# First full hand-synchronised kernel for the pre-norm graph-attention layer: node pass, edge pass with segmented scans, and cross-partition fix-up

A Trainium2 kernel in raw Bass, reviewed for correctness before it was run.

## The reference

~~~python
import numpy as np
import jax
import jax.numpy as jnp
def _softmax(x, axis=-1):
    return jax.nn.softmax(x, axis=axis)
def _gelu(x):
    return jax.nn.gelu(x, approximate=True)
def _silu(x):
    return jax.nn.silu(x)
def _sigmoid(x):
    return jax.nn.sigmoid(x)
def _layernorm(x, axis=-1, eps=1e-05):
    m = jnp.mean(x, axis=axis, keepdims=True)
    v = jnp.var(x, axis=axis, keepdims=True)
    return (x - m) / jnp.sqrt(v + eps)
def _scatter_add(tgt, idx, src, axis=0):
    return tgt.at[idx].add(src)
def _segment_sum(src, seg, n):
    return jax.ops.segment_sum(src, seg, n)
kernel_name = 'mk_gnn_preln_d1_gnn_r64_0b2905'
def setup_inputs(seed: int=0):
    np.random.seed(seed)
    _w = jnp.asarray
    def _rec_inputs():
        import jax
        import jax.numpy as jnp
        _gk = jax.random.key(seed)
        x = -0.000202 + 1 * jax.random.normal(jax.random.fold_in(_gk, 1), (100000, 64), jnp.float32)
        src = jax.random.randint(jax.random.fold_in(_gk, 2), (50000,), 0, 100000, jnp.int32)
        dst = jax.random.randint(jax.random.fold_in(_gk, 3), (50000,), 0, 100000, jnp.int32)
        _o = jnp.argsort(dst, stable=True)
        src = src[_o]
        dst = dst[_o]
        edge_attr_16 = 0.000196303 + 1.00016 * jax.random.normal(jax.random.fold_in(_gk, 11), (50000, 16), jnp.float32)
        return (x, src, dst, edge_attr_16)
    x, src, dst, edge_attr_16 = _rec_inputs()
    def _L0_gnn_setup():
        import jax, jax.numpy as jnp
        import numpy as np
        N, E = (100000, 25000)
        IN_DIM, OUT_DIM, EDGE_DIM, H = (64, 64, 16, 4)
        HD = OUT_DIM // H
        NEG_SLOPE = 0.2
        EPS_SOFTMAX = 1e-08
        EPS_LN = 1e-05
        key = jax.random.key(seed)
        ks = jax.random.split(key, 8)
        return {'x': jax.random.normal(ks[0], (N, IN_DIM), jnp.float32), 'edge_index': jax.random.randint(ks[1], (2, E), 0, N, jnp.int64 if jax.config.jax_enable_x64 else jnp.int32), 'edge_attr': jax.random.normal(ks[2], (E, EDGE_DIM), jnp.float32), 'W_node': jax.random.normal(ks[3], (IN_DIM, OUT_DIM), jnp.float32) / np.sqrt(IN_DIM), 'W_edge': jax.random.normal(ks[4], (EDGE_DIM, H), jnp.float32) / np.sqrt(EDGE_DIM), 'attn_src': jax.random.normal(ks[5], (H, HD), jnp.float32), 'attn_dst': jax.random.normal(ks[6], (H, HD), jnp.float32), 'ln_gamma': jnp.ones((OUT_DIM,), jnp.float32), 'ln_beta': jnp.zeros((OUT_DIM,), jnp.float32)}
    _L0_gnn_all = _L0_gnn_setup()
    _L0_gnn_in = {k: v for k, v in _L0_gnn_all.items() if k in ('W_node', 'W_edge', 'attn_src', 'attn_dst', 'ln_gamma', 'ln_beta')}
    del _L0_gnn_all
    return {'x': x, 'src': src, 'dst': dst, 'edge_attr_16': edge_attr_16, 'L0_gnn_W_node': _L0_gnn_in['W_node'], 'L0_gnn_W_edge': _L0_gnn_in['W_edge'], 'L0_gnn_attn_src': _L0_gnn_in['attn_src'], 'L0_gnn_attn_dst': _L0_gnn_in['attn_dst'], 'L0_gnn_ln_gamma': _L0_gnn_in['ln_gamma'], 'L0_gnn_ln_beta': _L0_gnn_in['ln_beta']}
def reference(x, src, dst, edge_attr_16, L0_gnn_W_node, L0_gnn_W_edge, L0_gnn_attn_src, L0_gnn_attn_dst, L0_gnn_ln_gamma, L0_gnn_ln_beta):
    import jax
    import jax.numpy as jnp
    def _L0_gnn_ref(x, edge_index, edge_attr, W_node, W_edge, attn_src, attn_dst, ln_gamma, ln_beta):
        import jax, jax.numpy as jnp
        import numpy as np
        N, E = (100000, 25000)
        IN_DIM, OUT_DIM, EDGE_DIM, H = (64, 64, 16, 4)
        HD = OUT_DIM // H
        NEG_SLOPE = 0.2
        EPS_SOFTMAX = 1e-08
        EPS_LN = 1e-05
        n = x.shape[0]
        src, dst = (edge_index[0], edge_index[1])
        h = (x @ W_node).reshape(n, H, HD)
        a_src_node = jnp.einsum('nhd,hd->nh', h, attn_src)
        a_dst_node = jnp.einsum('nhd,hd->nh', h, attn_dst)
        e_score = edge_attr @ W_edge
        attn = a_src_node[src] + a_dst_node[dst] + e_score
        attn = jnp.where(attn >= 0, attn, NEG_SLOPE * attn)
        attn_max = jnp.zeros((n, H), attn.dtype).at[dst].max(attn)
        attn = jnp.exp(attn - attn_max[dst])
        attn_sum = jnp.zeros((n, H), attn.dtype).at[dst].add(attn)
        attn = attn / (attn_sum[dst] + EPS_SOFTMAX)
        msg = h[src] * attn[:, :, None]
        out = jnp.zeros((n, H, HD), h.dtype).at[dst].add(msg).reshape(n, OUT_DIM)
        y = out + h.reshape(n, OUT_DIM)
        mu = jnp.mean(y, axis=-1, keepdims=True)
        var = jnp.mean((y - mu) ** 2, axis=-1, keepdims=True)
        return (y - mu) * jax.lax.rsqrt(var + EPS_LN) * ln_gamma + ln_beta
    edge_index = jnp.stack([src, dst])
    h = jnp.maximum(_layernorm(x, axis=-1), 0.0)
    x = x + _L0_gnn_ref(h, edge_index, edge_attr_16, L0_gnn_W_node, L0_gnn_W_edge, L0_gnn_attn_src, L0_gnn_attn_dst, L0_gnn_ln_gamma, L0_gnn_ln_beta)
    return x
_drawn_inputs = setup_inputs
def setup_inputs(seed=0):
    import zlib
    import numpy as np
    out = dict(_drawn_inputs(seed))
    spreads = {'L0_gnn_ln_gamma': (1.0, 0.2), 'L0_gnn_ln_beta': (0.0, 0.1)}
    factors = {'L0_gnn_attn_dst': 13.022, 'edge_attr_16': 2.869, 'L0_gnn_W_edge': 2.807}
    for name, (base, spread) in spreads.items():
        noise = np.random.default_rng([zlib.crc32(name.encode()), seed]).standard_normal(out[name].shape)
        drawn = base * np.exp(spread * noise) if base else spread * noise
        out[name] = jnp.asarray(drawn.astype(out[name].dtype))
    for name, factor in factors.items():
        out[name] = (out[name] * factor).astype(out[name].dtype)
    return out
~~~

## The kernel

A first version; none has passed the check yet.

The kernel computes the layer in two passes over five hand-synchronised engine streams. The first pass normalises and projects all node rows and stores their edge-free result, and it projects the gathered source rows and keeps them in SBUF. The second pass walks the sorted edges in chunks of 14 per partition, runs the segment softmax and message sum as running-max and decayed scans, and scatters each finished destination row over the stored one. Runs that cross partitions are closed by a last fix-up unit, which transposes per-partition ends, scans them along a line and scatters one row per partition. Scratch such as `relu`, `squares`, `xT` and `nodes` is reused as views to stay inside SBUF.

~~~python
import concourse.bass as bass
from concourse import mybir
from contextlib import ExitStack
OWN_CHUNK = 21
class Steps:
    def __init__(self, engine, sem):
        self.engine, self.sem, self.base, self.n = engine, sem, 0, 0
    def enter(self, step, per_step):
        self.before, self.per_step = self.base + self.n, per_step
        self.base, self.n = self.before + per_step * step, 0
    def leave(self, turns):
        assert self.n == self.per_step, (self.n, self.per_step)
        self.base, self.n = self.before + self.per_step * turns, 0
    def link(self, instruction):
        instruction.then_inc(self.sem, 1)
        self.n += 1
        self.engine.wait_ge(self.sem, self.base + self.n)
class Unit:
    def __init__(self, u, kind, idx, turn, slot, ring, half=0):
        self.u, self.kind, self.idx, self.turn = u, kind, idx, turn
        self.slot, self.ring, self.half = slot, ring, half
def gnn_layer_kernel(nc, x, src, dst, edge_attr, w_node, w_edge, attn_src, attn_dst, gamma, beta, out):
    f32, i32 = mybir.dt.float32, mybir.dt.int32
    ALU, ACT, AX = mybir.AluOpType, mybir.ActivationFunctionType, mybir.AxisListType
    P = 128
    N, F = x.shape
    E, ED = edge_attr.shape
    H = w_edge.shape[1]
    HD = F // H
    EPS_LN, EPS_SOFTMAX, NEG_SLOPE = 1e-5, 1e-8, 0.2
    U = 14
    EDGES = -(-E // (P * U)) * U
    CHUNKS = EDGES // U
    LAST_E = E - (P - 1) * EDGES
    ROWS = N // P // 2 * 2
    DC = 2 * U
    REST = ROWS - (CHUNKS - 1) * DC
    TAIL = N - P * ROWS
    PT = TAIL // 2
    assert CHUNKS % 2 == 0 and 0 < LAST_E <= EDGES and 0 < REST and REST + 2 <= DC and TAIL % 2 == 0
    UNITS = 3 * CHUNKS
    STEPS = CHUNKS // 2
    ROWS_A = 112
    NONE = float(1 << 20)
    SCORES = U * F
    SQUARES = SCORES + U * H
    G = F + H
    ctx = ExitStack()
    with ctx:
        def sb(name, shape, dt=f32):
            return ctx.enter_context(nc.sbuf_tensor(name, shape, dt))
        def sem(name):
            return ctx.enter_context(nc.semaphore(name))
        src_rows = sb("src_rows", [P, EDGES, F])
        src_score = sb("src_score", [P, EDGES, H])
        attr = sb("attr", [P, EDGES, ED])
        src_idx = sb("src_idx", [P, EDGES], i32)
        dst_int = sb("dst_int", [P, EDGES + 2], i32)
        dst_f = sb("dst_f", [P, EDGES + 2])
        continues = sb("continues", [P, EDGES])
        head = sb("head", [P, EDGES + 1])
        head_end = sb("head_end", [P, EDGES])
        gather_idx = sb("gather_idx", [P, EDGES], i32)
        scatter_idx = sb("scatter_idx", [P, EDGES], i32)
        flag = dst_int[:, 0:EDGES].bitcast(f32)
        fix_idx = sb("fix_idx", [P, 1], i32)
        fix_f = sb("fix_f", [P, 4])
        ident = sb("ident", [P, P])
        center = sb("center", [P, P])
        w_two = sb("w_two", [P, F])
        w_pair = sb("w_pair", [P, P])
        w_pair_centered = sb("w_pair_centered", [P, P])
        w_row = sb("w_row", [P, 4])
        score_w = sb("score_w", [P, 2, 2, H])
        ones_pair = sb("ones_pair", [P, 2])
        gamma_b = sb("gamma_b", [P, F])
        beta_b = sb("beta_b", [P, F])
        wedge_b = sb("wedge_b", [P, ED, H])
        idx_now = sb("idx_now", [P, 2, U], i32)
        out_idx_now = sb("out_idx_now", [P, 2, U], i32)
        gathered = sb("gathered", [P, 2, U, F])
        nodes = sb("nodes", [P, 2 * DC * F])
        nodes_v = nodes[:, :].rearrange("p (s j f) -> p s j f", s=2, f=F)
        done_rows = sb("done_rows", [P, 2, U, F])
        xT = sb("xT", [P, 2, U * F])
        squares = sb("squares", [P, 2, U * F])
        relu = sb("relu", [P, 2, U * F])
        attn_b = relu[:, 0, 0:2 * F].rearrange("p (n f) -> p n f", n=2)
        attn_w = relu[:, 1, 0:2 * F].rearrange("p (n f) -> p n f", n=2)
        work = sb("work", [P, 2, U * F])
        var = sb("var", [P, 2, U])
        part = sb("part", [P, 2, U])
        std = sb("std", [P, 2, U])
        rstd = sb("rstd", [P, 2, U])
        dscore = sb("dscore", [P, H, U])
        escore = sb("escore", [P, H, U])
        raw = sb("raw", [P, H, U])
        score = sb("score", [P, H, U + 1])
        cont4 = sb("cont4", [P, H, U + 1])
        peak = sb("peak", [P, H, U + 1])
        args = sb("args", [P, 2, H, U])
        exps = sb("exps", [P, 2, H, U])
        decay4 = sb("decay4", [P, H, U + 1])
        inv = sb("inv", [P, H, U])
        mean = sb("mean", [P, U])
        peak_t = sb("peak_t", [P, H, U])
        head_add = sb("head_add", [P, G + H])
        head_sum = sb("head_sum", [P, G])
        head_peak = sb("head_peak", [P, H])
        R = G * (U + 1)
        decay = nodes[:, 0:R].rearrange("p (g k) -> p g k", g=G)
        terms = nodes[:, R:2 * R].rearrange("p (g k) -> p g k", g=G)
        sums = nodes[:, 2 * R:3 * R].rearrange("p (g k) -> p g k", g=G)
        psT = ctx.enter_context(nc.psum_tensor("psT", [P, 1024], f32))
        psC = ctx.enter_context(nc.psum_tensor("psC", [P, 1024], f32))
        psH = [ctx.enter_context(nc.psum_tensor(f"psH{r}", [P, 1024], f32)) for r in range(2)]
        weights_in = sem("weights_in")
        src_in = sem("src_in")
        dst_in = sem("dst_in")
        attr_in = sem("attr_in")
        nodes_in = [sem(f"nodes_in{s}") for s in range(2)]
        rows_gathered = [sem(f"rows_gathered{s}") for s in range(2)]
        rows_stored = [sem(f"rows_stored{s}") for s in range(2)]
        rows_scattered = [sem(f"rows_scattered{s}") for s in range(2)]
        pads_set = sem("pads_set")
        idx_staged = sem("idx_staged")
        out_idx_staged = sem("out_idx_staged")
        pool_const = sem("pool_const")
        const_ready = sem("const_ready")
        flags_ready = sem("flags_ready")
        turned = sem("turned")
        turned_copied = sem("turned_copied")
        centered = sem("centered")
        relu_ready = sem("relu_ready")
        h_ready = sem("h_ready")
        h_free = sem("h_free")
        h_squared = sem("h_squared")
        var_ready = sem("var_ready")
        std_ready = sem("std_ready")
        rows_done = sem("rows_done")
        args_ready = sem("args_ready")
        exps_ready = sem("exps_ready")
        decay_ready = sem("decay_ready")
        decay_long = sem("decay_long")
        y_centered = sem("y_centered")
        y_squared = sem("y_squared")
        var2_ready = sem("var2_ready")
        std2_ready = sem("std2_ready")
        final_done = sem("final_done")
        dve_steps = sem("dve_steps")
        ends_ready = sem("ends_ready")
        ends_turned = sem("ends_turned")
        fix_args = sem("fix_args")
        fix_exps = sem("fix_exps")
        fix_args2 = sem("fix_args2")
        fix_exps2 = sem("fix_exps2")
        totals_ready = sem("totals_ready")
        totals_turned = sem("totals_turned")
        fix_gathered = sem("fix_gathered")
        fix_scattered = sem("fix_scattered")
        block = ctx.enter_context(nc.Block())
        PER_GATHER = 16 * U
        def unit1(s, i):
            if isinstance(s, int) and 6 * s + i >= UNITS:
                return unit2(0, 6 * s + i - UNITS)
            it, k = divmod(i, 3)
            return Unit(s * 6 + i, "node" if k else "src", s * 2 + it, s + it // 2, it % 2, i % 2, max(k - 1, 0))
        def unit2(s, j):
            return Unit(s * 2 + (UNITS + j), "dst", s * 2 + j, s + j // 2, j % 2, j % 2)
        FIX = unit2(0, CHUNKS)
        def partition_rows(dram, width):
            return dram[0:(P - 1) * EDGES].rearrange("(p k) -> p k", p=P - 1) if width == 1 else \
                dram[0:(P - 1) * EDGES, :].rearrange("(p k) d -> p k d", p=P - 1)
        x_main = x[0:P * ROWS, :].rearrange("(p j) f -> p (j f)", j=ROWS)
        x_tail = x[P * ROWS:N, :].rearrange("(p j) f -> p (j f)", j=2)
        out_main = out[0:P * ROWS, :].rearrange("(p j) f -> p (j f)", j=ROWS)
        out_tail = out[P * ROWS:N, :].rearrange("(p j) f -> p (j f)", j=2)
        ends = relu[:, :, :].rearrange("p r c -> p (r c)")[:, 0:5 * G].rearrange("p (n g) -> p n g", n=5)
        ends_t = squares[0:G, :, :].rearrange("p r c -> p (r c)")[:, 0:5 * P].rearrange("p (n q) -> p n q", n=5)
        line = xT[0:G, :, :].rearrange("p r c -> p (r c)")[:, 0:12 * (P + 1)].rearrange("p (n q) -> p n q", n=12)
        totals = line[:, 11, 0:P]
        def ends_ps(n):
            return psT[0:G, n * P:(n + 1) * P] if n < 4 else psT[0:G, 512:512 + P]
        @block.sync
        def _(sp):
            def edge_parts(tile, dram, width, done):
                full = partition_rows(dram, width)
                sp.dma_start(tile[0:ROWS_A], full[0:ROWS_A]).then_inc(done, 16)
                sp.dma_start(tile[ROWS_A:P - 1], full[ROWS_A:P - 1]).then_inc(done, 16)
                last = dram[(P - 1) * EDGES:E] if width == 1 else dram[(P - 1) * EDGES:E, :]
                sp.dma_start(tile[P - 1:P, 0:LAST_E], last.unsqueeze(0)).then_inc(done, 16)
            def load_nodes(u):
                at = u.idx * (DC * F)
                sp.dma_start(nodes[:, u.slot * DC * F:(u.slot + 1) * DC * F],
                             x_main[:, bass.ds(at, DC * F)]).then_inc(nodes_in[u.slot], 16)
            sp.wait_ge(pads_set, 3)
            edge_parts(src_idx[:, :], src, 1, src_in)
            for u in (unit1(0, 0), unit1(0, 3)):
                load_nodes(u)
            sp.dma_start(w_two[0:F, :], w_node).then_inc(weights_in, 16)
            sp.dma_start(w_two[F:P, :], w_node).then_inc(weights_in, 16)
            for n, a in enumerate((attn_src, attn_dst)):
                sp.dma_start(attn_b[:, n, :], a.rearrange("h d -> (h d)").partition_broadcast(P)).then_inc(weights_in, 16)
            sp.dma_start(gamma_b[:, :], gamma.partition_broadcast(P)).then_inc(weights_in, 16)
            sp.dma_start(beta_b[:, :], beta.partition_broadcast(P)).then_inc(weights_in, 16)
            sp.dma_start(wedge_b[:, :, :].rearrange("p d h -> p (d h)"),
                         w_edge.rearrange("d h -> (d h)").partition_broadcast(P)).then_inc(weights_in, 16)
            edge_parts(dst_int[:, 1:EDGES + 1], dst, 1, dst_in)
            for to, at in ((dst_int[1:P, 0:1], EDGES - 1), (dst_int[0:P - 1, EDGES + 1:EDGES + 2], EDGES)):
                step = dst[at:at + (P - 2) * EDGES + 1:EDGES]
                sp.dma_start(to, step.unsqueeze(1), allow_slow_non_contiguous=True).then_inc(dst_in, 16)
            edge_parts(attr[:, :, :], edge_attr, ED, attr_in)
            def store(u):
                sp.wait_ge(rows_done, u.idx + 1)
                sp.dma_start(out_main[:, bass.ds(u.idx * (DC * F), DC * F)],
                             nodes[:, u.slot * DC * F:(u.slot + 1) * DC * F]).then_inc(rows_stored[u.slot], 16)
                sp.wait_ge(rows_stored[u.slot], 16 * (u.turn + 1))
            with sp.Fori(0, STEPS - 2) as s:
                for i in (0, 3):
                    store(unit1(s, i))
                    load_nodes(unit1(s, i + 6))
            for t in range(2 * STEPS - 4, 2 * STEPS - 1):
                store(unit1(0, 3 * t))
                if t + 2 < CHUNKS - 1:
                    load_nodes(unit1(0, 3 * (t + 2)))
                elif t + 2 == CHUNKS - 1:
                    base = DC * F
                    sp.dma_start(nodes[:, base:base + REST * F],
                                 x_main[:, (t + 2) * DC * F:ROWS * F]).then_inc(nodes_in[1], 16)
                    sp.dma_start(nodes[0:PT, base + REST * F:base + (REST + 2) * F], x_tail).then_inc(nodes_in[1], 16)
            sp.wait_ge(rows_done, CHUNKS)
            sp.dma_start(out_main[:, (CHUNKS - 1) * DC * F:ROWS * F],
                         nodes[:, DC * F:(DC + REST) * F]).then_inc(rows_stored[1], 16)
            sp.dma_start(out_tail, nodes[0:PT, (DC + REST) * F:(DC + REST + 2) * F])\
                .then_inc(rows_stored[1], 16)
            sp.wait_ge(rows_stored[0], 16 * STEPS)
            sp.wait_ge(rows_stored[1], 16 * (STEPS + 1))
        @block.gpsimd
        def _(pool):
            nc.gpsimd.memset(src_idx[96:P, :], 0).then_inc(pads_set, 1)
            nc.gpsimd.memset(attr[96:P, LAST_E:, :], 0.0).then_inc(pads_set, 1)
            nc.gpsimd.memset(dst_int[:, :], int(NONE)).then_inc(pads_set, 1)
            def gather(idx, u):
                nc.gpsimd.tensor_copy(idx_now[:, u.slot, :], idx[:, bass.ds(u.idx * U, U)]).then_inc(idx_staged, 1)
                pool.wait_ge(idx_staged, u.idx + 1 + (CHUNKS if u.kind == "dst" else 0))
                for k in range(U):
                    nc.gpsimd.indirect_dma_start(
                        out=gathered[:, u.slot, k, :], out_offset=None, in_=x[:, :],
                        in_offset=bass.IndirectOffsetOnAxis(ap=idx_now[:, u.slot, k:k + 1], axis=0),
                        bounds_check=N - 1, oob_is_err=False).then_inc(rows_gathered[u.slot], 16)
            def scatter(u):
                pool.wait_ge(final_done, u.idx + 1)
                nc.gpsimd.tensor_copy(out_idx_now[:, u.slot, :],
                                      scatter_idx[:, bass.ds(u.idx * U, U)]).then_inc(out_idx_staged, 1)
                pool.wait_ge(out_idx_staged, u.idx + 1)
                for k in range(U):
                    nc.gpsimd.indirect_dma_start(
                        out=out[:, :],
                        out_offset=bass.IndirectOffsetOnAxis(ap=out_idx_now[:, u.slot, k:k + 1], axis=0),
                        in_=done_rows[:, u.slot, k, :], in_offset=None,
                        bounds_check=N - 1, oob_is_err=False).then_inc(rows_scattered[u.slot], 16)
            pool.wait_ge(src_in, 48)
            gather(src_idx, unit1(0, 0))
            nc.gpsimd.memset(ident[:, :], 0.0).then_inc(pool_const, 1)
            pool.wait_ge(pool_const, 1)
            nc.gpsimd.affine_select(out=ident[:, :], in_=ident[:, :], compare_op=ALU.not_equal, fill=1.0, base=0,
                                    pattern=[[-1, P]], channel_multiplier=1).then_inc(pool_const, 1)
            gather(src_idx, unit1(0, 3))
            with pool.Fori(0, STEPS - 1) as s:
                for i in (6, 9):
                    u = unit1(s, i)
                    pool.wait_ge(turned, u.u - 5)
                    pool.wait_ge(rows_gathered[u.slot], PER_GATHER * u.turn)
                    gather(src_idx, u)
            pool.wait_ge(flags_ready, 1)
            for j in range(2):
                u = unit2(0, j)
                pool.wait_ge(turned, UNITS - 5 + 3 * j)
                pool.wait_ge(rows_gathered[u.slot], PER_GATHER * STEPS)
                gather(gather_idx, u)
            for slot in range(2):
                pool.wait_ge(rows_stored[slot], 16 * (STEPS + slot))
            with pool.Fori(0, STEPS - 1) as s:
                for j in range(2):
                    before, u = unit2(s, j), unit2(s, j + 2)
                    pool.wait_ge(final_done, before.idx + 1)
                    pool.wait_ge(rows_gathered[u.slot], PER_GATHER * (u.turn + STEPS))
                    gather(gather_idx, u)
                    pool.wait_ge(rows_scattered[u.slot], PER_GATHER * before.turn)
                    scatter(before)
            for j in range(CHUNKS - 2, CHUNKS):
                u = unit2(0, j)
                pool.wait_ge(rows_scattered[u.slot], PER_GATHER * u.turn)
                scatter(u)
            pool.wait_ge(final_done, CHUNKS - 1)
            nc.gpsimd.indirect_dma_start(
                out=gathered[:, FIX.slot, 0, :], out_offset=None, in_=x[:, :],
                in_offset=bass.IndirectOffsetOnAxis(ap=gather_idx[:, 0:1], axis=0),
                bounds_check=N - 1, oob_is_err=False).then_inc(fix_gathered, 16)
            pool.wait_ge(final_done, CHUNKS + 1)
            nc.gpsimd.indirect_dma_start(
                out=out[:, :], out_offset=bass.IndirectOffsetOnAxis(ap=fix_idx[:, 0:1], axis=0),
                in_=done_rows[:, FIX.slot, 0, :], in_offset=None,
                bounds_check=N - 1, oob_is_err=False).then_inc(fix_scattered, 16)
            for slot in range(2):
                pool.wait_ge(rows_scattered[slot], PER_GATHER * STEPS)
            pool.wait_ge(fix_scattered, 16)
        @block.tensor
        def _(pe):
            def turn(u):
                if u.kind == "src":
                    pe.wait_ge(rows_gathered[u.slot], PER_GATHER * (u.turn + 1))
                elif u is FIX:
                    pe.wait_ge(fix_gathered, 16)
                elif u.kind == "dst":
                    pe.wait_ge(rows_gathered[u.slot], PER_GATHER * (u.turn + 1 + STEPS))
                else:
                    last = isinstance(u.idx, int) and u.idx == CHUNKS - 1
                    pe.wait_ge(nodes_in[u.slot], 16 * (u.turn + 1 + last))
                pe.wait_ge(turned_copied, u.u)
                rows = gathered[:, u.slot] if u.kind != "node" else \
                    nodes_v[:, u.slot, u.half * U:(u.half + 1) * U, :]
                for m in range(U // 2):
                    last = nc.tensor.transpose(psT[:, m * P:(m + 1) * P],
                                               rows[:, 2 * m:2 * m + 2, :].rearrange("p j f -> p (j f)"), ident[:, :])
                last.then_inc(turned, 1)
            def take_mean(u):
                pe.wait_ge(turned_copied, u.u + 1)
                pe.wait_ge(relu_ready, u.u)
                for a in range(0, U * F, 512):
                    b = min(a + 512, U * F)
                    last = nc.tensor.matmul(psC[:, a:b], center[:, :], xT[:, u.ring, a:b], start=True, stop=True)
                last.then_inc(centered, 1)
            def project(u):
                pe.wait_ge(relu_ready, u.u + 1)
                pe.wait_ge(h_free, u.u + 1)
                w = w_pair_centered if u.kind == "node" else w_pair
                for m in range(U // 2):
                    rows = relu[:, u.ring, m * P:(m + 1) * P]
                    nc.tensor.matmul(psH[u.ring][:, m * P:(m + 1) * P], rows, w[:, :], start=True, stop=True)
                    if u.kind != "node":
                        nc.tensor.matmul(psH[u.ring][:, SCORES + 2 * H * m:SCORES + 2 * H * (m + 1)], rows,
                                         score_w[:, int(u.kind == "dst")].rearrange("p r h -> p (r h)"),
                                         start=True, stop=True)
                    last = nc.tensor.matmul(psH[u.ring][:, SQUARES + 2 * m:SQUARES + 2 * (m + 1)],
                                            squares[:, u.ring, m * P:(m + 1) * P], ones_pair[:, :],
                                            start=True, stop=True)
                last.then_inc(h_ready, 1)
            pe.sem_inc(h_free, 2)
            pe.wait_ge(pool_const, 2)
            turn(unit1(0, 0))
            turn(unit1(0, 1))
            pe.wait_ge(const_ready, 1)
            take_mean(unit1(0, 0))
            with pe.Fori(0, STEPS - 1) as s:
                for i in range(6):
                    turn(unit1(s, i + 2))
                    take_mean(unit1(s, i + 1))
                    project(unit1(s, i))
            for i in range(6):
                if i < 4:
                    turn(unit1(STEPS - 1, i + 2))
                if i < 5:
                    take_mean(unit1(STEPS - 1, i + 1))
                project(unit1(STEPS - 1, i))
            with pe.Fori(0, STEPS) as s:
                for j in range(2):
                    turn(unit2(s, j))
                    take_mean(unit2(s, j))
                    project(unit2(s, j))
            turn(FIX)
            take_mean(FIX)
            project(FIX)
            pe.wait_ge(ends_ready, 1)
            for n in range(5):
                last = nc.tensor.transpose(ends_ps(n), ends[:, n, :], ident[:, :])
            last.then_inc(ends_turned, 1)
            pe.wait_ge(totals_ready, 1)
            nc.tensor.transpose(psC[:, 0:G], totals[:, :], ident[0:G, 0:G]).then_inc(totals_turned, 1)
        @block.scalar
        def _(act):
            def copy_turned(u):
                act.wait_ge(turned, u.u + 1)
                nc.scalar.copy(xT[:, u.ring, :], psT[:, 0:U * F]).then_inc(turned_copied, 1)
            def square_and_relu(u):
                act.wait_ge(centered, u.u + 1)
                nc.scalar.square(squares[:, u.ring, :], psC[:, 0:U * F])
                nc.scalar.activation(relu[:, u.ring, :], psC[:, 0:U * F], ACT.Relu).then_inc(relu_ready, 1)
            def square_h(u):
                act.wait_ge(h_ready, u.u + 1)
                if u.kind == "node":
                    nc.scalar.square(work[:, u.ring, :], psH[u.ring][:, 0:U * F]).then_inc(h_squared, 1)
            def root(u):
                act.wait_ge(var_ready, u.u + 1)
                nc.scalar.sqrt(std[:, u.ring, :], var[:, u.ring, :]).then_inc(std_ready, 1)
            copy_turned(unit1(0, 0))
            copy_turned(unit1(0, 1))
            square_and_relu(unit1(0, 0))
            def step(s, i, last=False):
                square_h(unit1(s, i - 1))
                if not last:
                    copy_turned(unit1(s, i + 1))
                square_and_relu(unit1(s, i))
                root(unit1(s, i - 1))
            with act.Fori(0, STEPS - 1) as s:
                for i in range(1, 7):
                    step(s, i)
            for i in range(1, 6):
                step(STEPS - 1, i, last=i == 5)
            square_h(unit1(STEPS - 1, 5))
            root(unit1(STEPS - 1, 5))
            def front(u):
                copy_turned(u)
                square_and_relu(u)
                root(u)
            def final(n):
                act.wait_ge(y_centered, n)
                y = done_rows[:, 0 if isinstance(n, int) else slot_of[0], :, :]
                nc.scalar.square(work[:, 1, :], y.rearrange("p j f -> p (j f)")).then_inc(y_squared, 1)
                act.wait_ge(var2_ready, n)
                nc.scalar.sqrt(std[:, 1, :], var[:, 1, :]).then_inc(std2_ready, 1)
            slot_of = [0]
            with act.Fori(0, STEPS) as s:
                for j in range(2):
                    u = unit2(s, j)
                    slot_of[0] = u.slot
                    front(u)
                    act.wait_ge(args_ready, u.idx + 1)
                    nc.scalar.activation(exps[:, :, :, :], args[:, :, :, :], ACT.Exp).then_inc(exps_ready, 1)
                    act.wait_ge(decay_ready, u.idx + 1)
                    for h in range(H):
                        nc.scalar.copy(decay[:, h * HD:(h + 1) * HD, :],
                                       decay4[:, h, :].unsqueeze(1).broadcast_to([P, HD, U + 1]))
                    nc.scalar.copy(decay[:, F:G, :], decay4[:, :, :]).then_inc(decay_long, 1)
                    final(u.idx + 1)
            front(FIX)
            act.wait_ge(ends_turned, 1)
            nc.scalar.copy(ends_t[:, 0:4, :].rearrange("p n q -> p (n q)"), psT[0:G, 0:512])
            nc.scalar.copy(ends_t[:, 4, :], psT[0:G, 512:512 + P]).then_inc(ends_turned, 1)
            act.wait_ge(fix_args, 1)
            nc.scalar.activation(line[:, 4:6, 0:P], line[:, 2:4, 0:P], ACT.Exp).then_inc(fix_exps, 1)
            act.wait_ge(fix_args2, 1)
            nc.scalar.activation(line[:, 4:6, 0:P], line[:, 2:4, 0:P], ACT.Exp).then_inc(fix_exps2, 1)
            final(CHUNKS + 1)
        @block.vector
        def _(dve):
            V = nc.vector
            own = Steps(dve, dve_steps)
            link = own.link
            V.memset(center[:, :], 0.0)
            V.memset(w_pair[:, :], 0.0)
            V.memset(w_pair_centered[:, :], 0.0)
            V.memset(score_w[:, :, :, :], 0.0)
            link(V.memset(ones_pair[:, :], 0.0))
            for r in range(2):
                lo = r * F
                V.memset(center[lo:lo + F, lo:lo + F], -1.0 / F)
                link(V.memset(ones_pair[lo:lo + F, r:r + 1], 1.0))
            dve.wait_ge(pool_const, 2)
            V.tensor_tensor(center[:, :], center[:, :], ident[:, :], ALU.add)
            dve.wait_ge(weights_in, 7 * 16)
            link(V.tensor_reduce(w_row[:, 0:1], w_two[:, :], AX.X, ALU.add))
            V.tensor_scalar(w_row[:, 1:2], w_row[:, 0:1], 1.0 / F, None, ALU.mult)
            for n in range(2):
                V.tensor_tensor(attn_w[:, n, :], w_two[:, :], attn_b[:, n, :], ALU.mult)
            link(V.memset(w_row[:, 2:3], 0.0))
            for r in range(2):
                lo = r * F
                V.tensor_copy(w_pair[lo:lo + F, lo:lo + F], w_two[lo:lo + F, :])
                V.tensor_scalar(w_pair_centered[lo:lo + F, lo:lo + F], w_two[lo:lo + F, :],
                                w_row[lo:lo + F, 1:2], None, ALU.subtract)
                for n in range(2):
                    last = V.tensor_reduce(score_w[lo:lo + F, n, r, :],
                                           attn_w[lo:lo + F, n, :].rearrange("p (h d) -> p h d", h=H), AX.X, ALU.add)
            last.then_inc(const_ready, 1)
            dve.wait_ge(dst_in, 5 * 16)
            link(V.tensor_copy(dst_f[:, :], dst_int[:, :]))
            link(V.memset(dst_f[0:1, 0:1], -1.0))
            here, prev, nxt = dst_f[:, 1:EDGES + 1], dst_f[:, 0:EDGES], dst_f[:, 2:EDGES + 2]
            V.tensor_tensor(continues[:, :], here, prev, ALU.is_equal)
            V.tensor_scalar(head[:, 0:EDGES], here, dst_f[:, 0:1], None, ALU.is_equal)
            V.tensor_scalar(gather_idx[:, :], here, float(N - 1), None, ALU.min)
            link(V.tensor_tensor(flag, here, nxt, ALU.not_equal))
            V.memset(continues[:, 0:1], 0.0)
            link(V.memset(head[:, EDGES:EDGES + 1], 0.0))
            V.tensor_tensor(head_end[:, :], head[:, 0:EDGES], head[:, 1:EDGES + 1], ALU.subtract)
            link(V.tensor_tensor(flag, flag, head[:, 0:EDGES], ALU.is_gt))
            link(V.scalar_tensor_tensor(flag, here, NONE, flag, ALU.subtract, ALU.mult))
            V.tensor_scalar(scatter_idx[:, :], flag, NONE, None, ALU.add)
            link(V.tensor_tensor(fix_f[:, 0:1], here[:, EDGES - 1:EDGES], nxt[:, EDGES - 1:EDGES], ALU.is_equal))
            link(V.tensor_tensor(fix_f[:, 1:2], fix_f[:, 0:1], head[:, EDGES - 1:EDGES], ALU.mult))
            link(V.tensor_tensor(fix_f[:, 2:3], head[:, 0:1], fix_f[:, 1:2], ALU.is_gt))
            link(V.scalar_tensor_tensor(fix_f[:, 3:4], here[:, 0:1], NONE, fix_f[:, 2:3], ALU.subtract, ALU.mult))
            V.tensor_scalar(fix_idx[:, :], fix_f[:, 3:4], NONE, None, ALU.add).then_inc(flags_ready, 1)
            def variances(u):
                dve.wait_ge(h_ready, u.u + 1)
                sq = psH[u.ring][:, SQUARES:SQUARES + U]
                if u.kind != "node":
                    V.tensor_scalar(var[:, u.ring, :], sq, 1.0 / F, EPS_LN, ALU.mult, ALU.add).then_inc(var_ready, 1)
                    return
                V.tensor_scalar(part[:, 0, :], sq, EPS_LN / F, EPS_LN * EPS_LN, ALU.mult, ALU.add)
                dve.wait_ge(h_squared, u.idx * 2 + (u.half + 1))
                link(V.tensor_reduce(part[:, 1, :], work[:, u.ring, :].rearrange("p (j f) -> p j f", f=F), AX.X, ALU.add))
                V.scalar_tensor_tensor(var[:, u.ring, :], part[:, 1, :], 1.0 / F, part[:, 0, :],
                                       ALU.mult, ALU.add).then_inc(var_ready, 1)
            def wide(ap, n=F):
                return ap.unsqueeze(2).broadcast_to([P, U, n])
            def every(ap):
                return ap.unsqueeze(1).broadcast_to([P, U, F])
            def h_of(u):
                return psH[u.ring][:, 0:U * F].rearrange("p (j f) -> p j f", f=F)
            def scores_of(u):
                return psH[u.ring][:, SCORES:SQUARES].rearrange("p (j h) -> p j h", h=H)
            def finish(u):
                dve.wait_ge(std_ready, u.u + 1)
                link(V.reciprocal(rstd[:, u.ring, :], std[:, u.ring, :]))
                if u.kind == "src":
                    at = bass.ds(u.idx * U, U)
                    V.tensor_tensor(src_score[:, at, :], scores_of(u), wide(rstd[:, u.ring, :], H), ALU.mult)
                    V.tensor_tensor(src_rows[:, at, :], h_of(u), wide(rstd[:, u.ring, :]), ALU.mult).then_inc(h_free, 1)
                    return
                y = done_rows[:, u.ring]
                x_rows = nodes_v[:, u.slot, u.half * U:(u.half + 1) * U, :]
                V.tensor_tensor(y, h_of(u), wide(rstd[:, u.ring, :]), ALU.mult).then_inc(h_free, 1)
                dve.wait_ge(h_free, u.u + 3)
                link(V.tensor_tensor(y, y, every(gamma_b[:, :]), ALU.mult))
                link(V.tensor_tensor(y, y, every(beta_b[:, :]), ALU.add))
                last = V.tensor_tensor(x_rows, y, x_rows, ALU.add)
                if u.half == 1:
                    last.then_inc(rows_done, 1)
            def step(s, i):
                variances(unit1(s, i))
                finish(unit1(s, i - 1))
            variances(unit1(0, 0))
            with dve.Fori(0, STEPS - 1) as s:
                own.enter(s, 6 + 4 * 3)
                for i in range(1, 7):
                    step(s, i)
                own.leave(STEPS - 1)
            for i in range(1, 6):
                step(STEPS - 1, i)
            finish(unit1(STEPS - 1, 5))
            dve.wait_ge(attr_in, 48)
            for slot in range(2):
                dve.wait_ge(rows_stored[slot], 16 * (STEPS + slot))
            V.memset(sums, 0.0)
            V.memset(peak[:, :, :], 0.0)
            V.memset(cont4[:, :, :], 0.0)
            V.memset(decay4[:, :, :], 0.0)
            V.memset(head_sum[:, :], 0.0)
            link(V.memset(head_peak[:, :], 0.0))
            def heads(ap):
                return ap.unsqueeze(2).broadcast_to([P, H, HD, U])
            def output(u, n):
                y = done_rows[:, u.slot, :, :]
                agg = work[:, 0, :].rearrange("p (j f) -> p j f", f=F)
                if u is not FIX:
                    dve.wait_ge(rows_scattered[u.slot], PER_GATHER * u.turn)
                else:
                    dve.wait_ge(rows_scattered[u.slot], PER_GATHER * STEPS)
                V.tensor_tensor(y, h_of(u), wide(rstd[:, u.ring, :]), ALU.mult).then_inc(h_free, 1)
                dve.wait_ge(h_free, u.u + 3)
                link(V.tensor_tensor(y, y, agg, ALU.add))
                link(V.tensor_reduce(mean[:, :], y, AX.X, ALU.add))
                link(V.tensor_scalar(mean[:, :], mean[:, :], 1.0 / F, None, ALU.mult))
                V.tensor_tensor(y, y, wide(mean[:, :]), ALU.subtract).then_inc(y_centered, 1)
                dve.wait_ge(y_squared, n)
                link(V.tensor_reduce(part[:, 1, :], work[:, 1, :].rearrange("p (j f) -> p j f", f=F), AX.X, ALU.add))
                V.tensor_scalar(var[:, 1, :], part[:, 1, :], 1.0 / F, EPS_LN, ALU.mult, ALU.add).then_inc(var2_ready, 1)
                dve.wait_ge(std2_ready, n)
                link(V.reciprocal(rstd[:, 1, :], std[:, 1, :]))
                link(V.tensor_tensor(y, y, wide(rstd[:, 1, :]), ALU.mult))
                link(V.tensor_tensor(y, y, every(gamma_b[:, :]), ALU.mult))
                link(V.tensor_tensor(y, y, every(beta_b[:, :]), ALU.add))
                V.tensor_tensor(y, y, gathered[:, u.slot, :, :], ALU.add).then_inc(final_done, 1)
            def chunk(u):
                at = bass.ds(u.idx * U, U)
                tmp = work[:, 1, :].rearrange("p (k h d) -> p k h d", h=H, d=ED)
                V.tensor_copy(score[:, :, 0:1], peak[:, :, U:U + 1])
                V.tensor_copy(terms[:, :, 0:1], sums[:, :, U:U + 1])
                V.tensor_copy(cont4[:, :, 1:U + 1], continues[:, at].unsqueeze(1).broadcast_to([P, H, U]))
                link(V.tensor_tensor(tmp, attr[:, at, :].unsqueeze(2).broadcast_to([P, U, H, ED]),
                                     wedge_b[:, :, :].rearrange("p d h -> p h d").unsqueeze(1)
                                     .broadcast_to([P, U, H, ED]), ALU.mult))
                link(V.tensor_reduce(escore[:, :, :].rearrange("p h k -> p k h"), tmp, AX.X, ALU.add))
                V.tensor_tensor(raw[:, :, :], src_score[:, at, :].rearrange("p k h -> p h k"), escore[:, :, :], ALU.add)
                variances(u)
                dve.wait_ge(std_ready, u.u + 1)
                link(V.reciprocal(rstd[:, 0, :], std[:, u.ring, :]))
                link(V.tensor_tensor(dscore[:, :, :], scores_of(u).rearrange("p j h -> p h j"),
                                     rstd[:, 0, :].unsqueeze(1).broadcast_to([P, H, U]), ALU.mult))
                link(V.tensor_tensor(raw[:, :, :], raw[:, :, :], dscore[:, :, :], ALU.add))
                link(V.scalar_tensor_tensor(score[:, :, 1:U + 1], raw[:, :, :], NEG_SLOPE, raw[:, :, :],
                                            ALU.mult, ALU.max))
                link(V.tensor_tensor_scan(peak[:, :, :].rearrange("p h k -> p (h k)"),
                                          cont4[:, :, :].rearrange("p h k -> p (h k)"),
                                          score[:, :, :].rearrange("p h k -> p (h k)"), 0.0, ALU.mult, ALU.max))
                V.tensor_tensor(args[:, 0], score[:, :, 1:U + 1], peak[:, :, 1:U + 1], ALU.subtract)
                link(V.tensor_tensor(args[:, 1], peak[:, :, 0:U], peak[:, :, 1:U + 1], ALU.subtract))
                V.tensor_scalar(args[:, 1], args[:, 1], 0.0, None, ALU.min).then_inc(args_ready, 1)
                dve.wait_ge(exps_ready, u.idx + 1)
                V.tensor_tensor(decay4[:, :, 1:U + 1], exps[:, 1], cont4[:, :, 1:U + 1], ALU.mult).then_inc(decay_ready, 1)
                V.tensor_copy(terms[:, F:G, 1:U + 1], exps[:, 0])
                for h in range(H):
                    last = V.tensor_tensor(terms[:, h * HD:(h + 1) * HD, 1:U + 1],
                                           src_rows[:, at, h * HD:(h + 1) * HD].rearrange("p k d -> p d k"),
                                           exps[:, 0, h, :].unsqueeze(1).broadcast_to([P, HD, U]), ALU.mult)
                link(last)
                dve.wait_ge(decay_long, u.idx + 1)
                link(V.tensor_tensor_scan(sums.rearrange("p g k -> p (g k)"), decay.rearrange("p g k -> p (g k)"),
                                          terms.rearrange("p g k -> p (g k)"), 0.0, ALU.mult, ALU.add))
                V.tensor_tensor(decay[:, :, 0:U], sums[:, :, 1:U + 1],
                                head_end[:, at].unsqueeze(1).broadcast_to([P, G, U]), ALU.mult)
                V.tensor_tensor(peak_t[:, :, :], peak[:, :, 1:U + 1],
                                head_end[:, at].unsqueeze(1).broadcast_to([P, H, U]), ALU.mult)
                link(V.tensor_scalar(inv[:, :, :], sums[:, F:G, 1:U + 1], EPS_SOFTMAX, None, ALU.add))
                V.tensor_reduce(head_add[:, 0:G], decay[:, :, 0:U], AX.X, ALU.add)
                V.tensor_reduce(head_add[:, G:G + H], peak_t[:, :, :], AX.X, ALU.add)
                link(V.reciprocal(inv[:, :, :], inv[:, :, :]))
                V.tensor_tensor(head_sum[:, :], head_sum[:, :], head_add[:, 0:G], ALU.add)
                V.tensor_tensor(head_peak[:, :], head_peak[:, :], head_add[:, G:G + H], ALU.add)
                agg = work[:, 0, :].rearrange("p (j f) -> p f j", f=F)
                for h in range(H):
                    last = V.tensor_tensor(agg[:, h * HD:(h + 1) * HD, :], sums[:, h * HD:(h + 1) * HD, 1:U + 1],
                                           inv[:, h, :].unsqueeze(1).broadcast_to([P, HD, U]), ALU.mult)
                link(last)
                output(u, u.idx + 1)
            with dve.Fori(0, STEPS) as s:
                own.enter(s, 2 * OWN_CHUNK)
                for j in range(2):
                    chunk(unit2(s, j))
                own.leave(STEPS)
            u = FIX
            for h in range(H):
                f0, f1 = h * HD, (h + 1) * HD
                V.tensor_copy(ends[:, 0, f0:f1], peak[:, h, U:U + 1].broadcast_to([P, HD]))
                V.tensor_copy(ends[:, 1, f0:f1], head_peak[:, h:h + 1].broadcast_to([P, HD]))
            V.tensor_copy(ends[:, 0, F:G], peak[:, :, U])
            V.tensor_copy(ends[:, 1, F:G], head_peak[:, :])
            V.tensor_copy(ends[:, 2, :], sums[:, :, U])
            V.tensor_copy(ends[:, 3, :], head_sum[:, :])
            V.tensor_copy(ends[:, 4, :], head[:, EDGES - 1:EDGES].broadcast_to([P, G])).then_inc(ends_ready, 1)
            variances(u)
            dve.wait_ge(std_ready, u.u + 1)
            link(V.reciprocal(rstd[:, 0, :], std[:, u.ring, :]))
            dve.wait_ge(ends_turned, 2)
            last_peak, head_peak_t, last_sum, head_sum_t, whole = (ends_t[:, n, :] for n in range(5))
            V.memset(line[:, 0:2, 0:1], 0.0)
            link(V.tensor_tensor_scan(line[:, 0, 1:P + 1], whole, last_peak, 0.0, ALU.mult, ALU.max))
            V.tensor_tensor(line[:, 2, 0:P], line[:, 0, 0:P], line[:, 0, 1:P + 1], ALU.subtract)
            link(V.tensor_tensor(line[:, 3, 0:P], last_peak, line[:, 0, 1:P + 1], ALU.subtract))
            V.tensor_scalar(line[:, 2:4, 0:P], line[:, 2:4, 0:P], 0.0, None, ALU.min).then_inc(fix_args, 1)
            dve.wait_ge(fix_exps, 1)
            V.tensor_tensor(line[:, 6, 0:P], line[:, 4, 0:P], whole, ALU.mult)
            link(V.tensor_tensor(line[:, 7, 0:P], line[:, 5, 0:P], last_sum, ALU.mult))
            link(V.tensor_tensor_scan(line[:, 1, 1:P + 1], line[:, 6, 0:P], line[:, 7, 0:P], 0.0, ALU.mult, ALU.add))
            link(V.tensor_tensor(line[:, 8, 0:P], line[:, 0, 0:P], head_peak_t, ALU.max))
            V.tensor_tensor(line[:, 2, 0:P], line[:, 0, 0:P], line[:, 8, 0:P], ALU.subtract)
            V.tensor_tensor(line[:, 3, 0:P], head_peak_t, line[:, 8, 0:P], ALU.subtract).then_inc(fix_args2, 1)
            dve.wait_ge(fix_exps2, 1)
            V.tensor_tensor(line[:, 9, 0:P], line[:, 4, 0:P], line[:, 1, 0:P], ALU.mult)
            link(V.tensor_tensor(line[:, 10, 0:P], line[:, 5, 0:P], head_sum_t, ALU.mult))
            V.tensor_tensor(totals, line[:, 9, 0:P], line[:, 10, 0:P], ALU.add).then_inc(totals_ready, 1)
            dve.wait_ge(totals_turned, 1)
            link(V.tensor_scalar(inv[:, :, 0], psC[:, F:G], EPS_SOFTMAX, None, ALU.add))
            link(V.reciprocal(inv[:, :, 0], inv[:, :, 0]))
            link(V.tensor_tensor(work[:, 0, 0:F].rearrange("p (h d) -> p h d", h=H),
                                 psC[:, 0:F].rearrange("p (h d) -> p h d", h=H),
                                 inv[:, :, 0:1].broadcast_to([P, H, HD]), ALU.mult))
            output(u, CHUNKS + 1)
_INS = ['x', 'src', 'dst', 'edge_attr_16', 'L0_gnn_W_node', 'L0_gnn_W_edge', 'L0_gnn_attn_src',
        'L0_gnn_attn_dst', 'L0_gnn_ln_gamma', 'L0_gnn_ln_beta']
def kernel(**inputs):
    import numpy as _np
    import concourse.bacc as _bacc
    from concourse import mybir as _mybir
    from concourse.bass_utils import run_bass_kernel_spmd as _run
    nc = _bacc.Bacc("TRN2", target_bir_lowering=False, num_devices=1)
    arrays, args = {}, []
    for name in _INS:
        a = _np.ascontiguousarray(inputs[name])
        arrays[f"in_{name}_dram"] = a
        args.append(nc.dram_tensor(f"in_{name}_dram", a.shape, _mybir.dt.from_np(a.dtype), kind="ExternalInput").ap())
    out = nc.dram_tensor("out_0_dram", inputs["x"].shape, _mybir.dt.float32, kind="ExternalOutput").ap()
    gnn_layer_kernel(nc, *args, out)
    r = _run(nc, [arrays], core_ids=[0])
    return r.results[0]["out_0_dram"]
~~~

## The check

The check is the build for the chip, then a run in the instruction-level simulator with its race detector on. The run must end, and the outputs must be finite and agree with the reference within bounds. The ways it can end:

A. it passes
B. a data race: two accesses to the same memory (SBUF, PSUM or DRAM) that nothing orders, a PSUM bank conflict among them
C. a semaphore race: a wait that different increments can meet, or an increment or clear that is not ordered with a wait and can change what the wait sees
D. deadlock or hang: instructions wait on each other for ever, whether the build finds the cycle, the simulator stops, or the run times out
E. NaN or inf turns up in an output or on the way
F. wrong values: finite, but they differ from the reference by more than the check allows
G. a read of memory that was never written or still holds another tile's data, or an access out of bounds
H. the build refuses the kernel: no space, an operand or instruction that the hardware rules do not allow, or a check of the builder such as low-precision accumulation
I. the chip stops the program with an error

## The review, before the run

Sizes. `EDGES`=392, `CHUNKS`=28, `STEPS`=14, `UNITS`=84, `REST`=24, `PT`=80. SBUF adds up to about 209,080 bytes per partition against about 212,800 usable, so it fits narrowly. PSUM is four tensors of two banks, exactly eight. Every matmul output stays inside one bank.

Counts, found safe:
- Links per node-pass step: 4 + 6 + 8 = 18, matching `6 + 4 * 3`. Links per chunk: 21, matching `OWN_CHUNK`.
- `nodes_in[1]` ends at 15 × 16, matching `u.turn + 1 + last`. `rows_stored[1]` also ends at 15 × 16, matching `16 * (STEPS + slot)`.
- `h_free` starts at 2, so `project(u)` waits for unit u-2, and the DVE self-wait `u.u + 3` is exact.
- Gathers wait for the earlier `turned` or `final_done` and for the slot's full gather count before `idx_now` and `gathered` are reused.
- Scatters wait for all stores. `done_rows` is reused only after `rows_scattered`.
- A walk through PE, ACT and DVE over the first units and over the hand-over to `unit2` finds no cycle.

Initialisation. Edge pads are set before the loads (`pads_set`, 3). The last chunk's unused rows hold old finite data. `sums`, `peak`, `cont4` and `decay4` are cleared. No unwritten read was found.

Scan numerics. A zero in column 0 of `cont4` and `decay4` restarts each head and carries the previous chunk's value through `score` and `terms`. The `min 0` keeps exp bounded. The node variance `mean(c²) + eps*(sq/F + eps)` is algebraically right.

Doubtful place 1, the least trustworthy: the alias `ends`. It is `relu` flattened, columns 0 to 339, which lies wholly in ring 0. `FIX` is `unit2(0, 28)`, so its ring is also 0.

After the chunk loop, DVE goes straight into `V.tensor_copy(ends[:, 0, f0:f1], ...)`. Its first wait on the fix-up unit is in `variances(u)`, after `ends_ready` has been raised.

ACT's `front(FIX)` writes `relu[:, 0, :]`, and PE's `project(FIX)` reads it. That chain starts from Pool's `final_done` waits: `scatter` of chunk 27 needs 28, and only then is the fix row gathered. DVE's 28th `final_done` comes before the `ends` copies, so it does not cover them. ACT's `final` for chunk 27 precedes `front(FIX)`, so it gives no order in the other direction.

The DVE writes are therefore unordered with an ACT write and a PE read of the same bytes. In the likely timing the relu lands after `ends`, and PE then transposes relu data.

Doubtful place 2: PSUM in node units. ACT's `square_h` reads `psH[ring][:, 0:896]`, both banks, after `h_ready`. DVE's `variances` reads `SQUARES` (columns 952 to 965, second bank) after the same `h_ready`. The `h_squared` wait comes only after that DVE read. The Trainium skill's PSUM page counts two reads by different engines in one bank and quadrant as a collision. Whether the checker flags read against read is less certain.

Doubtful place 3: values. `chunk` puts the row's reciprocal in `rstd[:, 0, :]`, but `output` multiplies by `wide(rstd[:, u.ring, :])`. For odd chunks that is `rstd[:, 1, :]`, the second-norm reciprocal left by the previous chunk. The self term of about half the destination rows is scaled by the wrong factor, roughly 0.87 where about 1 is due. This would fail the comparison, but only after the run.

Other aliases are ordered. `attn_b` and `attn_w` are protected by `const_ready`. `ends_t` is written after PE's transposes, which follow `project(FIX)`. `line` is written after `ends_turned` reaches 2. `sums` and `terms` wait for `rows_stored`.

`ends_turned` is raised by PE and then by ACT, and ACT's increment follows its own wait, so the order is fixed.

The race detector should speak before any value is compared.

A 2%, B 78%, C 2%, D 3%, E 1%, F 7%, G 2%, H 4%, I 1%.
Forecast: B

## The result

The version failed with a data race.

~~~text
RaceCondition: Serialization hazard (Pool instruction with Q7 core 0 writing SBUF partitions 96-111 then Pool instruction with Q7 core 6 writing SBUF partitions 96-111): the earlier instruction is Pool instruction #6 and engine Pool is only synchronized with Pool instructions through #4 when the current instruction issues; two Q7 cores both reading, or both writing, the same 16 SBUF partitions at the same time can corrupt data and hang the Pool engine (seen on trn2 hardware). Make the Pool engine wait for the earlier instruction's completion before it issues the current one.
Earlier instruction:
I-136 :  PL Memset out=[dt.float32@attr_set+605568:[[6272, 32], [1, 2816]]] mode=Const constant=0  update:S[pads_set]++1
Current instruction:
I-137 :  PL Memset out=[dt.int32@dst_int_set:[[394, 128], [1, 394]]] mode=Const constant=1048576  update:S[pads_set]++1
~~~

## The repair

A later version passed the same check. Against the failing version:

~~~diff
--- before.py
+++ after.py
@@ -237,12 +237,10 @@
             sp.wait_ge(rows_stored[1], 16 * (STEPS + 1))
         @block.gpsimd
         def _(pool):
-            nc.gpsimd.memset(src_idx[96:P, :], 0).then_inc(pads_set, 1)
-            nc.gpsimd.memset(attr[96:P, LAST_E:, :], 0.0).then_inc(pads_set, 1)
-            nc.gpsimd.memset(dst_int[:, :], int(NONE)).then_inc(pads_set, 1)
             def gather(idx, u):
                 nc.gpsimd.tensor_copy(idx_now[:, u.slot, :], idx[:, bass.ds(u.idx * U, U)]).then_inc(idx_staged, 1)
-                pool.wait_ge(idx_staged, u.idx + 1 + (CHUNKS if u.kind == "dst" else 0))
+                pool.wait_ge(idx_staged, 1)
+                pool.sem_clear(idx_staged)
                 for k in range(U):
                     nc.gpsimd.indirect_dma_start(
                         out=gathered[:, u.slot, k, :], out_offset=None, in_=x[:, :],
@@ -252,7 +250,8 @@
                 pool.wait_ge(final_done, u.idx + 1)
                 nc.gpsimd.tensor_copy(out_idx_now[:, u.slot, :],
                                       scatter_idx[:, bass.ds(u.idx * U, U)]).then_inc(out_idx_staged, 1)
-                pool.wait_ge(out_idx_staged, u.idx + 1)
+                pool.wait_ge(out_idx_staged, 1)
+                pool.sem_clear(out_idx_staged)
                 for k in range(U):
                     nc.gpsimd.indirect_dma_start(
                         out=out[:, :],
@@ -447,6 +446,9 @@
             V = nc.vector
             own = Steps(dve, dve_steps)
             link = own.link
+            V.memset(src_idx[96:P, :], 0).then_inc(pads_set, 1)
+            V.memset(dst_int[:, :], int(NONE)).then_inc(pads_set, 1)
+            V.memset(attr[96:P, LAST_E:, :], 0.0).then_inc(pads_set, 1)
             V.memset(center[:, :], 0.0)
             V.memset(w_pair[:, :], 0.0)
             V.memset(w_pair_centered[:, :], 0.0)
@@ -498,8 +500,8 @@
                 if u.kind != "node":
                     V.tensor_scalar(var[:, u.ring, :], sq, 1.0 / F, EPS_LN, ALU.mult, ALU.add).then_inc(var_ready, 1)
                     return
+                dve.wait_ge(h_squared, u.idx * 2 + (u.half + 1))
                 V.tensor_scalar(part[:, 0, :], sq, EPS_LN / F, EPS_LN * EPS_LN, ALU.mult, ALU.add)
-                dve.wait_ge(h_squared, u.idx * 2 + (u.half + 1))
                 link(V.tensor_reduce(part[:, 1, :], work[:, u.ring, :].rearrange("p (j f) -> p j f", f=F), AX.X, ALU.add))
                 V.scalar_tensor_tensor(var[:, u.ring, :], part[:, 1, :], 1.0 / F, part[:, 0, :],
                                        ALU.mult, ALU.add).then_inc(var_ready, 1)
@@ -631,6 +633,7 @@
                     chunk(unit2(s, j))
                 own.leave(STEPS)
             u = FIX
+            variances(u)
             for h in range(H):
                 f0, f1 = h * HD, (h + 1) * HD
                 V.tensor_copy(ends[:, 0, f0:f1], peak[:, h, U:U + 1].broadcast_to([P, HD]))
@@ -640,7 +643,6 @@
             V.tensor_copy(ends[:, 2, :], sums[:, :, U])
             V.tensor_copy(ends[:, 3, :], head_sum[:, :])
             V.tensor_copy(ends[:, 4, :], head[:, EDGES - 1:EDGES].broadcast_to([P, G])).then_inc(ends_ready, 1)
-            variances(u)
             dve.wait_ge(std_ready, u.u + 1)
             link(V.reciprocal(rstd[:, 0, :], std[:, u.ring, :]))
             dve.wait_ge(ends_turned, 2)
~~~

## Which parts matter

Each of these was run through the same check:

- the repair without its part at lines 255 to 255 (from `pool.wait_ge(out_idx_staged, u.idx + 1)`) of the failing version: passed the check
- only the part of the repair at lines 240 to 245 (from `nc.gpsimd.memset(src_idx[96:P, :], 0).then_inc(pads_set, 1)`) of the failing version: deadlocked ("DeadlockException: Deadlock detected! / simulate(): machine quiescent with 22 timeline(s) still parked — deadlock: /   core 0 I-1345: parked on SemWait { wait: SyncWait { sync_type: semaphore, id: 118, ant_name: Some("turned"), wait_mode: sem_ge_imm, wait_value: Some(1), wait_reg: None }, receive_overhead_ns: 8 }")
- only the part of the repair at lines 450 to 450 (from `V.memset(center[:, :], 0.0)`) of the failing version: failed with a data race ("RaceCondition: Single-core race (core 0) / WRITE(src_idx) without proper synchronization with prior op WRITE(src_idx) which is Pool instruction #5, but this WRITE is only synchronized with Pool instructions through #4. / Prior Instruction I-135 :  PL Memset out=[dt.int32@src_idx_set+37632:[[392, 32], [1, 392]]] mode=Const constant=0  update:S[pads_set]++1")
- the repair without its part at lines 240 to 245 (from `nc.gpsimd.memset(src_idx[96:P, :], 0).then_inc(pads_set, 1)`) of the failing version: failed with a data race ("RaceCondition: Single-core race (core 0) / WRITE(src_idx) without proper synchronization with prior op WRITE(src_idx) which is Pool instruction #5, but this WRITE is only synchronized with Pool instructions through #4. / Prior Instruction I-135 :  PL Memset out=[dt.int32@src_idx_set+37632:[[392, 32], [1, 392]]] mode=Const constant=0  update:S[pads_set]++1")
- the repair without its part at lines 450 to 450 (from `V.memset(center[:, :], 0.0)`) of the failing version: deadlocked ("DeadlockException: Deadlock detected! / simulate(): machine quiescent with 22 timeline(s) still parked — deadlock: /   core 0 I-1349: parked on SemWait { wait: SyncWait { sync_type: semaphore, id: 118, ant_name: Some("turned"), wait_mode: sem_ge_imm, wait_value: Some(1), wait_reg: None }, receive_overhead_ns: 8 }")
- the repair without its part at lines 501 to 502 (from `V.tensor_scalar(part[:, 0, :], sq, EPS_LN / F, EPS_LN * EPS_LN, ALU.mu`) of the failing version: failed with a data race ("PsumBankConflict: PSUM bank conflict (core 0): Activation READ(psH1) and the earlier DVE READ(psH1) both use PSUM bank 7, partitions 0-31, and nothing orders them: the earlier instruction is DVE instruction #45 and engine Activation is only synchronized with DVE instructions through #44. Two engines may not access one 2048-byte PSUM bank within the same 32-partition quadrant at the same time, reads included and whether or not their bytes overlap (here partitions 0-127 on DVE and 0-127 on Activation): the bank is one single-ported RAM per partition and th")

## Why

The fault is in the first three instructions of the Pool block:

- `nc.gpsimd.memset(src_idx[96:P, :], 0)` starts at partition 96 and covers 32 partitions.
- `nc.gpsimd.memset(attr[96:P, LAST_E:, :], 0.0)` does the same.
- `nc.gpsimd.memset(dst_int[:, :], int(NONE))` starts at partition 0 and covers 128.

Each raises `pads_set`, but Pool never waits on `pads_set`; only SP does, with `sp.wait_ge(pads_set, 3)`.

The tool's "Earlier instruction" is the `attr` memset. With `LAST_E` = 50000 - 127 × 392 = 216, each row leaves (392 - 216) × 16 = 2816 elements, as printed. The current one is the `dst_int` memset.

The tool assigns partitions 96-111 to Q7 core 0 in the first and to core 6 in the second. The bytes lie in different tensors and do not overlap. The hazard is that two cores write the same 16 partitions at once, and Pool is "only synchronized with Pool instructions through #4" while the `attr` memset is #6. The `src_idx` and `attr` memsets share one start partition and one partition count, and that pair was not reported.

Two parts of the repair belong together. The part at lines 240 to 245 deletes the Pool memsets, and the part at line 450 issues the same three on the Vector engine with the same `pads_set` increments. This cures the fault: no Pool memset starts at 96 any more, Pool's remaining compute instructions all span 128 partitions from 0, and SP still waits for three increments before loading.

The runs show that each half needs the other:

- With the deletion only, SP's first instruction, `sp.wait_ge(pads_set, 3)`, has no increment left anywhere. The `src` load stands behind it, and Pool's first instruction is then `pool.wait_ge(src_in, 48)`. The first gather and the `pool_const` increments come after that. PE and the Vector engine stop at `pool_const`. ACT's first `copy_turned` waits for `turned` to reach 1, which matches the tool's text. Nothing holds a cycle; the producer is missing. The repair without line 450 deadlocks the same way.
- With the Vector memsets added but the Pool ones kept, both engines write `src_idx` unordered, and the tool reports WRITE against WRITE.

The part at lines 501 to 502 removes a second, separate fault. `variances` read `sq` in the second bank of `psH` while ACT's `square_h` could be reading both banks. Without this part the run ends in `PsumBankConflict` on psH1. Waiting for `h_squared` first orders the two reads.

Moving `variances(u)` ahead of the `ends` copies addresses a third place. It makes the Vector engine wait for PE's `project(FIX)` before writing the alias of `relu`. By the code those accesses were unordered before, but no run isolates this part.

The `out_idx_staged` change at line 255 has nothing to do with the result: without it the check passes. The like change to `idx_staged` is bundled with the deletion and was never separated.

A smaller cure for the reported fault alone would be `pool.wait_ge(pads_set, 2)` before the `dst_int` memset. Only two increments can exist at that point, so 2 means that both earlier memsets have finished. Not run; the PSUM fault would still remain.

The evidence leaves one thing open. `chunk` writes `rstd[:, 0, :]` and `output` reads `rstd[:, u.ring, :]`; the repair leaves both as they were and passes. As read, odd chunks use the wrong factor, and no run measures its effect.

## On a chip

The tool message says that two Q7 cores writing the same 16 partitions at once can corrupt data and hang the Pool engine, and that this was seen on trn2 hardware. The Trainium skill's GPSIMD reference supports the premise that consecutive Pool instructions do not hold the cores back from one another, but the harm to writes in flight rests on the tool message alone.

## The review in hindsight

The letter was right, but the place named was not the one that failed first. The gap is beside "Edge pads are set before the loads (`pads_set`, 3)." That statement is right, but the review checked the memsets only against SP's loads, and its text holds no check of them against one another.

The code shows three Pool writes in a row, each with `.then_inc(pads_set, 1)`, no Pool wait between them, and start partitions 96, 96 and 0. Those facts could be read before the run. The core assignment in the tool message, which makes them a hazard, was harder to foresee: the GPSIMD reference gives a fixed map of cores to partitions and warns of a read after another core's write, not of two writes.

The second doubtful place was correct and is confirmed by the PSUM conflict run; the review left open whether read against read is flagged, and it is. The `ends` alias, called least trustworthy, matches a move in the repair, but no run isolates it. The third place was forecast to fail the comparison; the repair leaves those lines alone and passes, so that prediction did not hold for this check, though the mismatch in the code still stands.

## What to carry to other kernels

When initialising writes move to another engine, remove the old ones and carry their semaphore increments along: the runs here that made only one half of the move either raced or deadlocked. Treat two engines reading one PSUM bank and quadrant as a conflict that needs ordering, whatever columns they read.
